# Masked-attention phase: shared-expert stages reordered against the router on the tensor, scalar and vector engines

A Trainium2 kernel in raw Bass, reviewed for correctness before it was run.

## The reference

~~~python
import numpy as np
import jax
import jax.numpy as jnp
def _softmax(x, axis=-1):
    return jax.nn.softmax(x, axis=axis)
def _gelu(x):
    return jax.nn.gelu(x, approximate=True)
def _silu(x):
    return jax.nn.silu(x)
def _sigmoid(x):
    return jax.nn.sigmoid(x)
def _layernorm(x, axis=-1, eps=1e-05):
    m = jnp.mean(x, axis=axis, keepdims=True)
    v = jnp.var(x, axis=axis, keepdims=True)
    return (x - m) / jnp.sqrt(v + eps)
def _scatter_add(tgt, idx, src, axis=0):
    return tgt.at[idx].add(src)
def _segment_sum(src, seg, n):
    return jax.ops.segment_sum(src, seg, n)
kernel_name = 'mk_xattn_ffn_d2_seqx_r8_625b05'
def setup_inputs(seed: int=0):
    np.random.seed(seed)
    _w = jnp.asarray
    def _rec_inputs():
        import jax
        import jax.numpy as jnp
        _rk = jax.random.key(seed)
        x = -0.0003929 + 0.9999 * jax.random.normal(jax.random.fold_in(_rk, 1), (32, 64, 256), jnp.float32)
        _lenS = 64 - jax.random.randint(jax.random.fold_in(_rk, 7), (32,), 0, max(1, 64 // 4) + 1, jnp.int32)
        _lenS2 = 64 - jax.random.randint(jax.random.fold_in(_rk, 8), (32,), 0, max(1, 64 // 4) + 1, jnp.int32)
        _ctx_2048P = jax.random.normal(jax.random.fold_in(_rk, 11), (32, 16, 256), jnp.float32)
        _ctx_2048c = jax.random.dirichlet(jax.random.fold_in(_rk, 511), 0.3 * jnp.ones((16,), jnp.float32), (32, 64))
        _ctx_2048t = jnp.einsum('bsk,bkd->bsd', _ctx_2048c, _ctx_2048P)
        _ctx_2048t = _ctx_2048t * jax.lax.rsqrt(jnp.mean(jnp.square(_ctx_2048t)) + 1e-12) * 0.953939
        ctx_2048 = 2.81802e-05 + 1.00001 * (_ctx_2048t + 0.3 * jax.random.normal(jax.random.fold_in(_rk, 611), (32, 64, 256), jnp.float32))
        _validS = jnp.arange(64)[None, :] < _lenS[:, None]
        _validS2 = jnp.arange(64)[None, :] < _lenS2[:, None]
        _causal = jnp.tril(jnp.ones((64, 64), dtype=bool))
        mask_BxS2_bk0 = jnp.logical_not(jnp.broadcast_to(_validS2[:, :], (32, 64)))
        return (x, ctx_2048, mask_BxS2_bk0)
    x, ctx_2048, mask_BxS2_bk0 = _rec_inputs()
    def _L0_xattn_setup():
        import jax, jax.numpy as jnp
        import numpy as np
        NUM_HEADS = 8
        def _proj(W, x):
            return jnp.einsum('oi,bin->bon', W, x)
        def _split_heads(x, h):
            B, D, N = x.shape
            return x.reshape(B, D, h, N // h).transpose(2, 0, 1, 3)
        def _mha(XQ, XK, XV, Wq, Wk, Wv, Wo):
            B, D, N = XQ.shape
            h = NUM_HEADS
            Nh = N // h
            q = _split_heads(_proj(Wq, XQ), h)
            k = _split_heads(_proj(Wk, XK), h)
            v = _split_heads(_proj(Wv, XV), h)
            scores = jnp.einsum('hbdn,hben->hbde', q, k) / jnp.sqrt(jnp.asarray(Nh, q.dtype))
            p = jax.nn.softmax(scores, axis=-1)
            out = jnp.einsum('hbde,hben->hbdn', p, v)
            attn_heads = out.transpose(1, 2, 0, 3).reshape(B, D, N)
            return _proj(Wo, XQ - attn_heads)
        key = jax.random.key(seed)
        ks = jax.random.split(key, 7)
        B, D, N = (16, 64, 256)
        sc = 1.0 / np.sqrt(D)
        return {'X_Query': jax.random.normal(ks[0], (B, D, N), jnp.float32), 'X_Key': jax.random.normal(ks[1], (B, D, N), jnp.float32), 'X_Value': jax.random.normal(ks[2], (B, D, N), jnp.float32), 'W_q': jax.random.normal(ks[3], (D, D), jnp.float32) * sc, 'W_k': jax.random.normal(ks[4], (D, D), jnp.float32) * sc, 'W_v': jax.random.normal(ks[5], (D, D), jnp.float32) * sc, 'W_o': jax.random.normal(ks[6], (D, D), jnp.float32) * sc}
    _L0_xattn_all = _L0_xattn_setup()
    _L0_xattn_in = {k: v for k, v in _L0_xattn_all.items() if k in ('W_q', 'W_k', 'W_v', 'W_o')}
    del _L0_xattn_all
    def _L0_ffn_setup():
        import jax, jax.numpy as jnp
        import numpy as np
        E, K, D, INTER, SH_INTER = (16, 2, 256, 176, 352)
        ROUTE_SCALE = 1.0
        def _moe_forward(x, gate_w, w1, b1, w2, b2, w3, b3, sw1, sb1, sw2, sb2, sw3, sb3):
            shape = x.shape
            xt = x.reshape(-1, shape[-1])
            T = xt.shape[0]
            probs = jax.nn.softmax((xt @ gate_w.T).astype(jnp.float32), axis=-1)
            topw, topi = jax.lax.top_k(probs, K)
            weights = (topw * ROUTE_SCALE).astype(x.dtype)
            cw = jnp.zeros((T, E), x.dtype).at[jnp.arange(T)[:, None], topi].add(weights)
            def step(acc, p):
                W1, B1, W2, B2, W3, B3, wcol = p
                h = jax.nn.silu(xt @ W1.T + B1) * (xt @ W3.T + B3)
                return (acc + wcol[:, None] * (h @ W2.T + B2), None)
            y, _ = jax.lax.scan(step, jnp.zeros_like(xt), (w1, b1, w2, b2, w3, b3, cw.T))
            z = jax.nn.silu(xt @ sw1.T + sb1) * (xt @ sw3.T + sb3) @ sw2.T + sb2
            return (y + z).reshape(shape)
        key = jax.random.key(seed)
        k = jax.random.split(key, 14)
        s = jnp.float32(0.02)
        return {'x': jax.random.normal(k[0], (2, 64, D), jnp.float32), 'gate_w': jax.random.normal(k[1], (E, D), jnp.float32) * s, 'w1': jax.random.normal(k[2], (E, INTER, D), jnp.float32) * s, 'b1': jax.random.normal(k[3], (E, INTER), jnp.float32) * s, 'w2': jax.random.normal(k[4], (E, D, INTER), jnp.float32) * s, 'b2': jax.random.normal(k[5], (E, D), jnp.float32) * s, 'w3': jax.random.normal(k[6], (E, INTER, D), jnp.float32) * s, 'b3': jax.random.normal(k[7], (E, INTER), jnp.float32) * s, 'sw1': jax.random.normal(k[8], (SH_INTER, D), jnp.float32) * s, 'sb1': jax.random.normal(k[9], (SH_INTER,), jnp.float32) * s, 'sw2': jax.random.normal(k[10], (D, SH_INTER), jnp.float32) * s, 'sb2': jax.random.normal(k[11], (D,), jnp.float32) * s, 'sw3': jax.random.normal(k[12], (SH_INTER, D), jnp.float32) * s, 'sb3': jax.random.normal(k[13], (SH_INTER,), jnp.float32) * s}
    _L0_ffn_all = _L0_ffn_setup()
    _L0_ffn_in = {k: v for k, v in _L0_ffn_all.items() if k in ('gate_w', 'w1', 'b1', 'w2', 'b2', 'w3', 'b3', 'sw1', 'sb1', 'sw2', 'sb2', 'sw3', 'sb3')}
    del _L0_ffn_all
    def _L1_xattn_setup():
        import jax, jax.numpy as jnp
        import numpy as np
        key = jax.random.key(seed)
        k1, k2, k3 = jax.random.split(key, 3)
        B, S, D, M = (8, 256, 256, 128)
        hidden_states = jax.random.normal(k1, (B, S, D), dtype=jnp.float32)
        memory_tokens = jax.random.normal(k2, (B, M, D), dtype=jnp.float32)
        memory_mask = jax.random.randint(k3, (B, M), 0, 2).astype(jnp.bool_)
        return {'hidden_states': hidden_states, 'memory_tokens': memory_tokens, 'memory_mask': memory_mask}
    _L1_xattn_all = _L1_xattn_setup()
    _L1_xattn_in = {k: v for k, v in _L1_xattn_all.items() if k in ()}
    del _L1_xattn_all
    def _L1_ffn_setup():
        import jax, jax.numpy as jnp
        import numpy as np
        HID = 256
        N_EXP = 32
        F_EXP = 96
        TOP_K = 6
        F_SH = 192
        B, S = (1, 128)
        key = jax.random.key(seed)
        ks = jax.random.split(key, 8)
        s = 0.02
        return {'hidden_states': jax.random.normal(ks[0], (B, S, HID), dtype=jnp.float32), 'gate_w': jax.random.normal(ks[1], (HID, N_EXP), dtype=jnp.float32) * s, 'wg': jax.random.normal(ks[2], (N_EXP, HID, F_EXP), dtype=jnp.float32) * s, 'wu': jax.random.normal(ks[3], (N_EXP, HID, F_EXP), dtype=jnp.float32) * s, 'wd': jax.random.normal(ks[4], (N_EXP, F_EXP, HID), dtype=jnp.float32) * s, 'sg': jax.random.normal(ks[5], (HID, F_SH), dtype=jnp.float32) * s, 'su': jax.random.normal(ks[6], (HID, F_SH), dtype=jnp.float32) * s, 'sd': jax.random.normal(ks[7], (F_SH, HID), dtype=jnp.float32) * s}
    _L1_ffn_all = _L1_ffn_setup()
    _L1_ffn_in = {k: v for k, v in _L1_ffn_all.items() if k in ('gate_w', 'wg', 'wu', 'wd', 'sg', 'su', 'sd')}
    del _L1_ffn_all
    return {'x': x, 'ctx_2048': ctx_2048, 'mask_BxS2_bk0': mask_BxS2_bk0, 'L0_xattn_W_q': _L0_xattn_in['W_q'], 'L0_xattn_W_k': _L0_xattn_in['W_k'], 'L0_xattn_W_v': _L0_xattn_in['W_v'], 'L0_xattn_W_o': _L0_xattn_in['W_o'], 'L0_ffn_gate_w': _L0_ffn_in['gate_w'], 'L0_ffn_w1': _L0_ffn_in['w1'], 'L0_ffn_b1': _L0_ffn_in['b1'], 'L0_ffn_w2': _L0_ffn_in['w2'], 'L0_ffn_b2': _L0_ffn_in['b2'], 'L0_ffn_w3': _L0_ffn_in['w3'], 'L0_ffn_b3': _L0_ffn_in['b3'], 'L0_ffn_sw1': _L0_ffn_in['sw1'], 'L0_ffn_sb1': _L0_ffn_in['sb1'], 'L0_ffn_sw2': _L0_ffn_in['sw2'], 'L0_ffn_sb2': _L0_ffn_in['sb2'], 'L0_ffn_sw3': _L0_ffn_in['sw3'], 'L0_ffn_sb3': _L0_ffn_in['sb3'], 'L1_ffn_gate_w': _L1_ffn_in['gate_w'], 'L1_ffn_wg': _L1_ffn_in['wg'], 'L1_ffn_wu': _L1_ffn_in['wu'], 'L1_ffn_wd': _L1_ffn_in['wd'], 'L1_ffn_sg': _L1_ffn_in['sg'], 'L1_ffn_su': _L1_ffn_in['su'], 'L1_ffn_sd': _L1_ffn_in['sd']}
def reference(x, ctx_2048, mask_BxS2_bk0, L0_xattn_W_q, L0_xattn_W_k, L0_xattn_W_v, L0_xattn_W_o, L0_ffn_gate_w, L0_ffn_w1, L0_ffn_b1, L0_ffn_w2, L0_ffn_b2, L0_ffn_w3, L0_ffn_b3, L0_ffn_sw1, L0_ffn_sb1, L0_ffn_sw2, L0_ffn_sb2, L0_ffn_sw3, L0_ffn_sb3, L1_ffn_gate_w, L1_ffn_wg, L1_ffn_wu, L1_ffn_wd, L1_ffn_sg, L1_ffn_su, L1_ffn_sd):
    import jax
    import jax.numpy as jnp
    def _L0_xattn_ref(X_Query, X_Key, X_Value, W_q, W_k, W_v, W_o):
        import jax, jax.numpy as jnp
        import numpy as np
        NUM_HEADS = 8
        def _proj(W, x):
            return jnp.einsum('oi,bin->bon', W, x)
        def _split_heads(x, h):
            B, D, N = x.shape
            return x.reshape(B, D, h, N // h).transpose(2, 0, 1, 3)
        def _mha(XQ, XK, XV, Wq, Wk, Wv, Wo):
            B, D, N = XQ.shape
            h = NUM_HEADS
            Nh = N // h
            q = _split_heads(_proj(Wq, XQ), h)
            k = _split_heads(_proj(Wk, XK), h)
            v = _split_heads(_proj(Wv, XV), h)
            scores = jnp.einsum('hbdn,hben->hbde', q, k) / jnp.sqrt(jnp.asarray(Nh, q.dtype))
            p = jax.nn.softmax(scores, axis=-1)
            out = jnp.einsum('hbde,hben->hbdn', p, v)
            attn_heads = out.transpose(1, 2, 0, 3).reshape(B, D, N)
            return _proj(Wo, XQ - attn_heads)
        return _mha(X_Query, X_Key, X_Value, W_q, W_k, W_v, W_o)
    def _L0_ffn_ref(x, gate_w, w1, b1, w2, b2, w3, b3, sw1, sb1, sw2, sb2, sw3, sb3):
        import jax, jax.numpy as jnp
        import numpy as np
        E, K, D, INTER, SH_INTER = (16, 2, 256, 176, 352)
        ROUTE_SCALE = 1.0
        def _moe_forward(x, gate_w, w1, b1, w2, b2, w3, b3, sw1, sb1, sw2, sb2, sw3, sb3):
            shape = x.shape
            xt = x.reshape(-1, shape[-1])
            T = xt.shape[0]
            probs = jax.nn.softmax((xt @ gate_w.T).astype(jnp.float32), axis=-1)
            topw, topi = jax.lax.top_k(probs, K)
            weights = (topw * ROUTE_SCALE).astype(x.dtype)
            cw = jnp.zeros((T, E), x.dtype).at[jnp.arange(T)[:, None], topi].add(weights)
            def step(acc, p):
                W1, B1, W2, B2, W3, B3, wcol = p
                h = jax.nn.silu(xt @ W1.T + B1) * (xt @ W3.T + B3)
                return (acc + wcol[:, None] * (h @ W2.T + B2), None)
            y, _ = jax.lax.scan(step, jnp.zeros_like(xt), (w1, b1, w2, b2, w3, b3, cw.T))
            z = jax.nn.silu(xt @ sw1.T + sb1) * (xt @ sw3.T + sb3) @ sw2.T + sb2
            return (y + z).reshape(shape)
        return _moe_forward(x, gate_w, w1, b1, w2, b2, w3, b3, sw1, sb1, sw2, sb2, sw3, sb3)
    def _L1_xattn_ref(hidden_states, memory_tokens, memory_mask):
        import jax, jax.numpy as jnp
        import numpy as np
        B, S, D = hidden_states.shape
        scale = 1.0 / jnp.sqrt(jnp.asarray(D, hidden_states.dtype))
        scores = jnp.einsum('bsd,bmd->bsm', hidden_states, memory_tokens) * scale
        neg_inf = jnp.asarray(-1e+30, scores.dtype)
        scores = jnp.where(memory_mask[:, None, :], scores, neg_inf)
        attn = jax.nn.softmax(scores, axis=-1)
        readout = jnp.einsum('bsm,bmd->bsd', attn, memory_tokens)
        valid_b = jnp.any(memory_mask, axis=-1)
        out = jnp.where(valid_b[:, None, None], readout, jnp.zeros_like(readout))
        return out
    def _L1_ffn_ref(hidden_states, gate_w, wg, wu, wd, sg, su, sd):
        import jax, jax.numpy as jnp
        import numpy as np
        HID = 256
        N_EXP = 32
        F_EXP = 96
        TOP_K = 6
        F_SH = 192
        B, S = (1, 128)
        orig_shape = hidden_states.shape
        x = hidden_states.reshape(-1, HID)
        scores = jax.nn.sigmoid(x @ gate_w)
        topk_w, topk_i = jax.lax.top_k(scores, TOP_K)
        topk_w = topk_w / (jnp.sum(topk_w, axis=-1, keepdims=True) + 1e-20)
        combine = jnp.sum(jax.nn.one_hot(topk_i, N_EXP, dtype=topk_w.dtype) * topk_w[..., None], axis=1)
        g = jnp.einsum('td,edf->tef', x, wg)
        u = jnp.einsum('td,edf->tef', x, wu)
        act = jax.nn.silu(g) * u
        routed = jnp.einsum('tef,efd,te->td', act, wd, combine)
        routed = routed.reshape(orig_shape)
        shared = jax.nn.silu(hidden_states @ sg) * (hidden_states @ su) @ sd
        return routed + shared
    x = x + _L0_xattn_ref(_layernorm(x, axis=-1), ctx_2048, ctx_2048, L0_xattn_W_q, L0_xattn_W_k, L0_xattn_W_v, L0_xattn_W_o)
    x = x + _L0_ffn_ref(_layernorm(x, axis=-1), L0_ffn_gate_w, L0_ffn_w1, L0_ffn_b1, L0_ffn_w2, L0_ffn_b2, L0_ffn_w3, L0_ffn_b3, L0_ffn_sw1, L0_ffn_sb1, L0_ffn_sw2, L0_ffn_sb2, L0_ffn_sw3, L0_ffn_sb3)
    x = x + _L1_xattn_ref(_layernorm(x, axis=-1), ctx_2048, mask_BxS2_bk0)
    x = x + _L1_ffn_ref(_layernorm(x, axis=-1), L1_ffn_gate_w, L1_ffn_wg, L1_ffn_wu, L1_ffn_wd, L1_ffn_sg, L1_ffn_su, L1_ffn_sd)
    return x
_drawn_inputs = setup_inputs
def setup_inputs(seed=0):
    import zlib
    import numpy as np
    out = dict(_drawn_inputs(seed))
    spreads = {}
    factors = {'L0_ffn_gate_w': 8.0,
     'L0_ffn_w1': 8.0,
     'L0_ffn_b1': 8.0,
     'L0_ffn_w2': 8.0,
     'L0_ffn_b2': 8.0,
     'L0_ffn_w3': 8.0,
     'L0_ffn_b3': 8.0,
     'L0_ffn_sw1': 4.486,
     'L0_ffn_sb1': 8.0,
     'L0_ffn_sw2': 4.414,
     'L0_ffn_sb2': 4.354,
     'L0_ffn_sw3': 4.417,
     'L0_ffn_sb3': 8.0,
     'L1_ffn_gate_w': 8.0,
     'L1_ffn_wg': 8.0,
     'L1_ffn_wu': 8.0,
     'L1_ffn_wd': 8.0,
     'L1_ffn_sg': 6.37,
     'L1_ffn_su': 6.221,
     'L1_ffn_sd': 6.206}
    for name, (base, spread) in spreads.items():
        noise = np.random.default_rng([zlib.crc32(name.encode()), seed]).standard_normal(out[name].shape)
        drawn = base * np.exp(spread * noise) if base else spread * noise
        out[name] = jnp.asarray(drawn.astype(out[name].dtype))
    for name, factor in factors.items():
        out[name] = (out[name] * factor).astype(out[name].dtype)
    return out
~~~

## The kernel before

This version passed the check below.

Parts that the change does not touch are left out, as marked.

~~~python
import concourse.bass as bass
from concourse import mybir
from contextlib import ExitStack
F32 = mybir.dt.float32
BF16 = mybir.dt.bfloat16
U32 = mybir.dt.uint32
I32 = mybir.dt.int32
U8 = mybir.dt.uint8
ALU = mybir.AluOpType
ACT = mybir.ActivationFunctionType
AX_X = mybir.AxisListType.X
P = 128
B, S, D = 32, 64, 256
TOKENS = B * S
NT = TOKENS // P
DC = D // P
HEADS, HD = 8, 32
HC = HEADS // DC
EPS = 1e-5
DEST = D
WEIGHT = D + 1
ROW = D + 2
LIST = TOKENS + P
RING = 8
TAB_PAD = 8
# ... lines 26 to 35 left out
LAYERS = [
# ... lines 37 to 70 left out
class Phase:
    def __init__(self, nc):
        self.nc, self.taken = nc, []
    def take(self, name):
        self.taken.append(self.nc.alloc_semaphore(name))
# ... lines 76 to 80 left out
def program(nc, a, out):
    ctx = ExitStack()
    with ctx:
        def sb(name, shape, dt=F32):
            return ctx.enter_context(nc.sbuf_tensor(name, shape, dt))
        def sem(name):
            return nc.alloc_semaphore(name)
# ... lines 88 to 111 left out
        m.bank = [ctx.enter_context(nc.psum_tensor(f"bank{i}", [P, 512], F32)) for i in range(6)]
        m.pair = ctx.enter_context(nc.psum_tensor("banks6_7", [P, 2, 512], F32))
        m.lists = [nc.dram_tensor(f"lists{l.n}", (l.list_rows, ROW), F32, kind="Internal").ap() for l in LAYERS]
        m.res = [nc.dram_tensor(f"results{l.n}", (l.out_rows, D), F32, kind="Internal").ap() for l in LAYERS]
# ... lines 116 to 121 left out
        with nc.sbuf_tensor("bias_in", [P, 16 * 352], F32) as m.bias_in:
# ... lines 123 to 155 left out
def setup(nc, m, a):
    ctx = ExitStack()
    with ctx:
# ... lines 159 to 163 left out
        it = ctx.enter_context(nc.sbuf_tensor("iota_tmp", [P, 6 * 32 + 1], I32))
# ... lines 165 to 213 left out
Q, H = 0, 1
class Norms:
    def __init__(self, nc, ctx, m, name, h_lag):
        sb = lambda n, shape: ctx.enter_context(nc.sbuf_tensor(f"{name}_{n}", [P, 2] + shape, F32))
# ... lines 218 to 227 left out
    def sides(self, u, j):
        return [side for side in (Q, H) if exists(self.tile(u, j, side)[0], NT)]
# ... lines 230 to 232 left out
def norm_mean(nc, dve, m, n, u, j):
    for side in n.sides(u, j):
        dve.wait_ge(n.s_stats[side], n.tile(u, j, side)[0] + 1)
        hold(dve, m)
        nc.vector.bn_aggr(n.mv[:, j % 2, side, :], n.stats[:, j % 2, side, :]).then_inc(n.s_mv[side], 1)
def norm_var(nc, dve, m, n, u, j):
    for side in n.sides(u, j):
        dve.wait_ge(n.s_mv[side], n.tile(u, j, side)[0] + 1)
    if n.sides(u, j):
        nc.vector.tensor_scalar(n.var[:, j % 2, :], n.mv[:, j % 2, :, 1], EPS, None, ALU.add).then_inc(n.s_var, 1)
def norm_rstd(nc, pool, m, n, u, j):
# ... lines 244 to 246 left out
    for side in n.sides(u, j):
        wait_reuse(pool, n.s_out[side], n.tile(u, j, side)[0], 2)
# ... lines 249 to 255 left out
def norm_apply(nc, act, m, n, u, j, side, x, readers):
    t, b = n.tile(u, j, side)
# ... lines 258 to 265 left out
class Router:
    def __init__(self, nc, ctx, m, l, bank):
        e, k = l.experts, l.top
        name = f"route{l.n}"
        sb = lambda n, shape, dt=F32: ctx.enter_context(nc.sbuf_tensor(f"{name}_{n}", [P, 2] + shape, dt))
# ... lines 271 to 276 left out
        self.cwT = ctx.enter_context(nc.sbuf_tensor(f"{name}_weightsT", [17, 2, P], F32))
# ... lines 278 to 282 left out
        self.cum = ctx.enter_context(nc.sbuf_tensor(f"{name}_chosen_before", [P, e], BF16))
# ... lines 284 to 297 left out
        tb = lambda n, shape, dt=F32: ctx.enter_context(nc.sbuf_tensor(f"{name}_{n}", shape, dt))
# ... lines 299 to 459 left out
TABLE_STEPS = 11
# ... lines 461 to 494 left out
class Shared:
    def __init__(self, nc, ctx, m, l):
# ... lines 497 to 500 left out
        self.act = ctx.enter_context(nc.sbuf_tensor(f"{name}_tanh", [P, 2, self.chunks, P], F32))
        self.hid = ctx.enter_context(nc.sbuf_tensor(f"{name}_hidden", [P, 2, self.chunks, P], F32))
# ... lines 503 to 505 left out
        if l.bias:
            self.biased = ctx.enter_context(nc.sbuf_tensor(f"{name}_gates", [P, 2, self.chunks, P], F32))
    def places(self, bank):
        return bank[0:self.l.shared[0][1], 0:self.chunks * P].rearrange("p (c n) -> p c n", c=self.chunks)
def shared_pe_in(nc, pe, m, s, r, t, b):
    wait_reuse(pe, s.s_hid, t, 1, s.groups)
    wait_reuse(pe, s.s_x, t, 1)
# ... lines 513 to 517 left out
    last.then_inc(s.s_gu, 1)
def shared_act(nc, act, m, s, t, b):
    act.wait_ge(s.s_gu, t + 1)
    wait_reuse(act, s.s_hid, t, 2, s.groups)
# ... lines 522 to 527 left out
    else:
        fs = s.l.shared[0][1]
        nc.scalar.activation(s.act[0:fs, b, :, :], s.places(s.gates), ACT.Tanh, scale=0.5).then_inc(s.s_act, 1)
def shared_dve_silu(nc, dve, m, s, t, b):
    dve.wait_ge(s.s_act, t + 1)
    rows = slice(0, P if s.l.bias else s.l.shared[0][1])
    gates = s.biased[:, b, :, :] if s.l.bias else s.places(s.gates)
    nc.vector.scalar_tensor_tensor(s.act[rows, b, :, :], s.act[rows, b, :, :], 1.0, gates, ALU.add, ALU.mult).then_inc(s.s_silu, 1)
def shared_dve_hidden(nc, dve, m, s, t, b):
    wait_reuse(dve, s.s_z, t, 2)
    dve.wait_ge(s.s_silu, t + 1)
# ... lines 539 to 542 left out
    else:
        fs = s.l.shared[0][1]
        nc.vector.tensor_tensor(s.hid[0:fs, b, :, :], s.act[0:fs, b, :, :], s.places(s.ups), ALU.mult).then_inc(s.s_hid, 1)
def shared_pe_out(nc, pe, m, s, r, t, b):
    l = s.l
    pe.wait_ge(s.s_hid, (t + 1) * s.groups)
# ... lines 549 to 563 left out
def attend_heads(nc, m, a):
    l = LAYERS[0]
    ctx = ExitStack()
    with ctx:
        def sb(name, shape, dt=F32):
            return ctx.enter_context(nc.sbuf_tensor(name, shape, dt))
# ... lines 570 to 575 left out
        r = Router(nc, ctx, m, l, h_ps)
        sh = Shared(nc, ctx, m, l)
        qT = sb("qT", [P, 2, DC, 2, S])
        kB = sb("kB", [P, 2, DC, 2, HC, S])
# ... lines 580 to 592 left out
        BH = P // HC
        small = small_loads(m, a)
        m.small_count = len(small)
        with nc.Block() as block:
            @block.tensor
            def _(pe):
# ... lines 599 to 642 left out
                def step(u, j):
# ... lines 644 to 660 left out
                    if exists(t4, NT):
                        shared_pe_out(nc, pe, m, sh, r, t4, b4)
                    if exists(t, NT):
                        scores(t, b)
                    if exists(t3, NT):
                        router_pe_rank(nc, pe, m, r, t3, b3)
                        shared_pe_in(nc, pe, m, sh, r, t3, b3)
                    if exists(t3, NT):
                        router_pe_weights(nc, pe, m, r, t3, b3)
# ... lines 670 to 675 left out
            def _(act):
# ... lines 677 to 701 left out
                def apply(u, j, side, readers):
                    if side in n.sides(u, j):
                        norm_apply(nc, act, m, n, u, j, side, token_rows(m, n.tile(u, j, side)[0]), readers)
                def step(u, j):
# ... lines 706 to 709 left out
                    if exists(t4, NT):
                        router_act_weights(nc, act, m, r, sh.s_z, t4, b4)
                        if isinstance(t4, int) and t4 == 0:
                            act.wait_ge(s_halved, 1)
                        shared_act(nc, act, m, sh, t4, b4)
                    if exists(t1, NT):
                        keep_probsT(t1, b1)
                    if exists(t3, NT):
                        first_small(act, m, t3)
                        router_act_hT(nc, act, m, r, sh.s_gu, t3, b3)
                    if exists(t, NT):
                        keep_qk(t, b)
# ... lines 722 to 750 left out
            def _(dve):
# ... lines 752 to 773 left out
                def step(u, j):
# ... lines 775 to 785 left out
                    if exists(t4, NT):
                        shared_dve_silu(nc, dve, m, sh, t4, b4)
                    if exists(t2, NT):
                        dve.wait_ge(s_x1, t2 + 1)
# ... lines 790 to 792 left out
                    if exists(t4, NT):
                        shared_dve_hidden(nc, dve, m, sh, t4, b4)
                    norm_shift(nc, dve, m, n, u, j)
                    if exists(t3, NT):
# ... lines 797 to 813 left out
                    if exists(t4, NT):
                        shared_dve_add(nc, dve, m, sh, t4)
                    if exists(t3, NT):
                        router_dve_weights0(nc, dve, m, r, t3, b3, u3, 1)
# ... lines 818 to 823 left out
                def halve():
# ... lines 825 to 827 left out
                    v.tensor_scalar(m.sw_out[1][:, :, :], m.sw_out[1][:, :, :], 0.5, None, ALU.mult).then_inc(s_halved, 1)
                v.memset(sh.act[:, :, :, :], 0.0)
                v.memset(sh.biased[:, :, :, :], 0.0)
                v.memset(n.mv[:, :, :, :], 1.0)
                for op in (v.memset(kB[:, :, :, :, :, :], 0.0), v.memset(vB[:, :, :, :, :], 0.0)):
# ... lines 833 to 863 left out
def experts(nc, m, l):
    ctx = ExitStack()
    with ctx:
        def sb(name, shape, dt=F32):
            return ctx.enter_context(nc.sbuf_tensor(f"moe{l.n}_{name}", shape, dt))
# ... lines 869 to 874 left out
        xT, hT = sb("rowsT", [P, 2, DC, P]), sb("hiddenT", [fc, 2, kc, P])
        gu, sil, hid = sb("gate_up", [P, 2, 2 * f]), sb("silu", [P, 2, f]), sb("hidden", [P, 2, f])
        s_in, s_out = [sem(f"rows_in{i}") for i in range(RING)], [sem(f"rows_out{i}") for i in range(RING)]
        s_xT_ps, s_xT, s_gu_ps, s_gu = sem("rowsT_ps"), sem("rowsT_sb"), sem("gate_up_ps"), sem("gate_up_sb")
# ... lines 879 to 881 left out
        with nc.Block() as block:
# ... lines 883 to 982 left out
            def _(dve):
                v = nc.vector
                def add_bias(t, k, e):
                    dve.wait_ge(s_gu_ps, t + 1)
                    wait_reuse(dve, s_hid, t, 2)
                    v.tensor_tensor(gu[:, k % 2, :], gu_ps[k % 2][:, 0:2 * f], m.bias_in[:, bass.ds(e * (2 * f), 2 * f)], ALU.add).then_inc(s_gu, 1)
                def hidden(t, k):
                    dve.wait_ge(s_sil, t + 1)
                    wait_reuse(dve, s_hT_ps, t, 2)
                    up = gu[:, k % 2, f:2 * f] if l.bias else gu_ps[k % 2][:, f:2 * f]
                    v.tensor_tensor(hid[:, k % 2, :], up, sil[:, k % 2, :], ALU.mult).then_inc(s_hid, 1)
                def keep_places(t, k, r):
                    dve.wait_ge(s_in[k], (r + 1) * 16)
                    if not isinstance(t, int) or t >= RING:
                        dve.wait_ge(s_out[k], r * 16)
                    v.tensor_copy(dest[:, k, :], rows[:, k, DEST:DEST + 1].bitcast(I32)).then_inc(s_dest, 1)
                def keep_hiddenT(t, k):
                    dve.wait_ge(s_hT_ps, t + 1)
                    wait_reuse(dve, s_y_ps, t, 2)
                    v.tensor_copy(hT[:, k % 2, :, :], hT_ps[k % 2][0:fc, 0:kc * P].rearrange("p (c n) -> p c n", c=kc)).then_inc(s_hT, 1)
                def scale(t, k, r):
                    dve.wait_ge(s_y_ps, t + 1)
                    if not isinstance(t, int) or t >= RING:
                        dve.wait_ge(s_out[k], r * 16)
                    v.tensor_scalar(y[:, k, :], y_ps[k % 2][:, 0:D], rows[:, k, WEIGHT:ROW], None, ALU.mult).then_inc(s_y, 1)
                def step(u, j, e=None):
                    p1, q1, _r = tile_of(u, j, -1, RING)
                    p2, q2, r2 = tile_of(u, j, -2, RING)
                    p3, q3, r3 = tile_of(u, j, -3, RING)
                    if exists(p1, n) and l.bias:
                        add_bias(p1, q1, e[0])
                    if exists(p2, n):
                        keep_hiddenT(p2, q2)
                        keep_places(p2, q2, r2)
                    if exists(p1, n):
                        hidden(p1, q1)
                    if exists(p3, n) and not l.bias:
                        scale(p3, q3, r3)
                if l.bias:
                    dve.wait_ge(m.sem_weights[l.n], weights_count(l))
                    pipeline(dve, step, n, RING, 0, 3,
                             lambda i, count: table_values(nc, m, mybir.EngineType.DVE, 0, i - 1, count, l.experts - 1))
                else:
                    pipeline(dve, step, n, RING, 0, 3)
            @block.gpsimd
            def _(pool):
                def send(u, j):
                    t, k, _r = tile_of(u, j, 0, RING)
                    if not exists(t, n):
                        return
                    pool.wait_ge(s_y, t + 1)
                    pool.wait_ge(s_dest, t + 1)
                    hold(pool, m)
                    pool.indirect_dma_start(m.res[l.n][:, :], bass.IndirectOffsetOnAxis(ap=dest[:, k, :].bitcast(U32), axis=0),
                                            y[:, k, :], None, bounds_check=l.out_rows - 1, oob_is_err=False).then_inc(s_out[k], 16)
                pipeline(pool, send, n, RING, 0, 0)
                for k in range(RING):
                    pool.wait_ge(s_out[k], 16 * (n // RING))
def attend_masked(nc, m, a):
    l0, l = LAYERS
    ctx = ExitStack()
    with ctx:
        def sb(name, shape, dt=F32):
            return ctx.enter_context(nc.sbuf_tensor("masked_" + name, shape, dt))
        def sem(name):
            return m.phase.take("masked_" + name)
        qT_ps, kT_ps, s_ps, pT_ps, o_ps, h_ps = m.bank
        n = Norms(nc, ctx, m, "norm1", 1)
        r = Router(nc, ctx, m, l, h_ps)
        sh = Shared(nc, ctx, m, l)
        res = sb("results", [P, 2, l0.top * D])
        qT, kT, pT = sb("qT", [P, 2, D]), sb("kT", [P, 2, D]), sb("probsT", [P, 2, P])
        sm, pr = sb("scores", [P, 2, S]), sb("probs", [P, 2, P])
        negmax, sums, rec = sb("neg_row_max", [P, 2, 1]), sb("row_sum", [P, 2, 1]), sb("recip", [P, 2, 1])
        keep, fill, valid = sb("keep", [P, NT, S]), sb("fill", [P, NT, S]), sb("valid", [P, NT])
        ctxt, val = sb("context", [P, 2, D]), sb("values", [P, 2, D])
        s_ctx, s_val = [sem("context_even"), sem("context_odd")], [sem("values_even"), sem("values_odd")]
        s_init, s_mask = sem("zeroed"), sem("mask_steps")
        s_res = [sem("results_even"), sem("results_odd")]
        s_add, s_sum = sem("first_added"), sem("all_added")
        s_qT, s_qT_sb, s_kT_sb, s_sc, s_sm, s_filled, s_max, s_exp = (
            sem("qT_ps"), sem("qT_sb"), sem("kT_sb"), sem("scores_ps"), sem("scores_sb"), sem("scores_filled"), sem("row_max"), sem("probs_done"))
        s_rec, s_valid, s_pT, s_pT_sb, s_o, s_x = sem("recip_done"), sem("scale_done"), sem("probsT_ps"), sem("probsT_sb"), sem("out_ps"), sem("x_done")
        with nc.Block() as block:
            @block.sync
            def _(sp):
                def load_results(t, b):
                    wait_reuse(sp, s_sum, t, 2)
                    sp.dma_start(res[:, b, :], m.res[0][bass.ds(t * (P * l0.top), P * l0.top), :].rearrange("(p k) d -> p (k d)", k=l0.top)).then_inc(s_res[b], 16)
                def load_context(t, b):
                    wait_reuse(sp, s_qT, t, 2)
                    sp.dma_start(ctxt[:, b, :], a["ctx"][bass.ds(t * P, P), :]).then_inc(s_ctx[b], 16)
                def load_values(t, b):
                    wait_reuse(sp, s_o, t, 2)
                    sp.dma_start(val[:, b, :], a["ctx"][bass.ds(t * P, P), :]).then_inc(s_val[b], 16)
                def step(u, j):
                    t0, b0, _u = tile_of(u, j, 2)
                    t, b, _u = tile_of(u, j, 1)
                    t1, b1, _u = tile_of(u, j, 0)
                    if exists(t0, NT):
                        load_results(t0, b0)
                    if exists(t, NT):
                        load_context(t, b)
                    if exists(t1, NT):
                        load_values(t1, b1)
                        load_experts(sp, m, a, l, t1)
                pipeline(sp, step, NT, 2, 2, 0)
            @block.tensor
            def _(pe):
                mm = nc.tensor.matmul
                def turn(t, b, u):
                    pe.wait_ge(s_ctx[b], u * 16 + 16)
                    pe.wait_ge(n.s_out[Q], t + 1)
                    wait_reuse(pe, s_qT_sb, t, 1)
                    wait_reuse(pe, s_kT_sb, t, 1)
                    for c in range(DC):
                        nc.tensor.transpose(qT_ps[:, c * P:(c + 1) * P], n.out[Q][:, b, c * P:(c + 1) * P], m.ident[:, :])
                        last = nc.tensor.transpose(kT_ps[:, c * P:(c + 1) * P], ctxt[:, b, c * P:(c + 1) * P], m.ident[:, :])
                    last.then_inc(s_qT, 1)
                def scores(t, b):
                    pe.wait_ge(s_qT_sb, t + 1)
                    pe.wait_ge(s_kT_sb, t + 1)
                    wait_reuse(pe, s_sm, t, 1)
                    for batch in range(2):
                        rows = slice(64 * batch, 64 * batch + 64)
                        for c in range(DC):
                            cols = slice(c * P + 64 * batch, c * P + 64 * batch + 64)
                            last = mm(s_ps[rows, 0:S], qT[:, b, cols], kT[:, b, cols], start=(c == 0), stop=(c == DC - 1))
                    last.then_inc(s_sc, 1)
                def turn_probs(t, b):
                    pe.wait_ge(s_exp, t + 1)
                    wait_reuse(pe, s_pT_sb, t, 1)
                    nc.tensor.transpose(pT_ps[:, 0:P], pr[:, b, :], m.ident[:, :]).then_inc(s_pT, 1)
                def attend(t, b, u):
                    pe.wait_ge(s_val[b], u * 16 + 16)
                    pe.wait_ge(s_pT_sb, t + 1)
                    wait_reuse(pe, s_x, t, 1)
                    mm(o_ps[:, 0:D], pT[:, b, :], val[:, b, :], start=True, stop=True).then_inc(s_o, 1)
                def step(u, j):
                    t, b, u0 = tile_of(u, j, 0)
                    t1, b1, u1 = tile_of(u, j, -1)
                    t2, b2, _u = tile_of(u, j, -2)
                    t3, b3, _u = tile_of(u, j, -3)
                    if exists(t, NT):
                        turn(t, b, u0)
                    if exists(t3, NT):
                        shared_pe_in(nc, pe, m, sh, r, t3, b3)
                    if exists(t, NT):
                        scores(t, b)
                    if exists(t1, NT):
                        turn_probs(t1, b1)
                    if exists(t2, NT):
                        router_pe_transpose(nc, pe, m, r, n.out[H], n.s_out[H], t2, b2)
                    if exists(t1, NT):
                        attend(t1, b1, u1)
                    if exists(t2, NT):
                        router_pe_logits(nc, pe, m, r, t2, b2)
                    if exists(t3, NT):
                        shared_pe_out(nc, pe, m, sh, r, t3, b3)
                    if exists(t2, NT):
                        router_pe_rank(nc, pe, m, r, t2, b2)
                pe.wait_ge(s_init, 1)
                pipeline(pe, step, NT, 2, 0, 3)
                router_pe_tables(nc, pe, m, r)
            @block.scalar
            def _(act):
                copy = lambda o, i: nc.scalar.activation(o, i, ACT.Copy)
                def keep_qT(t, b):
                    act.wait_ge(s_qT, t + 1)
                    wait_reuse(act, s_sc, t, 2)
                    copy(qT[:, b, :], qT_ps[:, 0:D]).then_inc(s_qT_sb, 1)
                def exps(t, b):
                    act.wait_ge(s_max, t + 1)
                    wait_reuse(act, s_pT, t, 2)
                    wait_reuse(act, s_valid, t, 2)
                    for batch in range(2):
                        rows = slice(64 * batch, 64 * batch + 64)
                        last = nc.scalar.activation(pr[rows, b, 64 * batch:64 * batch + 64], sm[rows, b, :], ACT.Exp,
                                                    bias=negmax[rows, b, :], accum_out=sums[rows, b, :])
                    last.then_inc(s_exp, 1)
                def keep_kT(t, b):
                    wait_reuse(act, s_sc, t, 2)
                    copy(kT[:, b, :], kT_ps[:, 0:D]).then_inc(s_kT_sb, 1)
                def keep_pT(t, b):
                    act.wait_ge(s_pT, t + 1)
                    wait_reuse(act, s_o, t, 2)
                    copy(pT[:, b, :], pT_ps[:, 0:P]).then_inc(s_pT_sb, 1)
                def apply(u, j, side, readers):
                    if side in n.sides(u, j):
                        norm_apply(nc, act, m, n, u, j, side, token_rows(m, n.tile(u, j, side)[0]), readers)
                def step(u, j):
                    t, b, _u = tile_of(u, j, 0)
                    t1, b1, _u = tile_of(u, j, -1)
                    t2, b2, u2 = tile_of(u, j, -2)
                    t3, b3, _u = tile_of(u, j, -3)
                    if exists(t, NT):
                        keep_qT(t, b)
                        keep_kT(t, b)
                    if exists(t1, NT):
                        keep_pT(t1, b1)
                    if exists(t2, NT):
                        router_act_hT(nc, act, m, r, sh.s_gu, t2, b2)
                    if exists(t3, NT):
                        shared_act(nc, act, m, sh, t3, b3)
                    if exists(t, NT):
                        exps(t, b)
                    if exists(t2, NT):
                        router_act_rows(nc, act, m, r, n.out[H], t2, b2, u2)
                        router_act_exps(nc, act, m, r, t2, b2)
                    apply(u, j, Q, [s_qT])
                    apply(u, j, H, [r.s_hT_ps, r.s_rows])
                act.wait_ge(s_init, 1)
                pipeline(act, step, NT, 2, 1, 3)
            @block.gpsimd
            def _(pool):
                def step(u, j):
                    t3, b3, _u = tile_of(u, j, -3)
                    half = l.top // 2
                    if exists(t3, NT):
                        router_pool_send(nc, pool, m, r, t3, b3, range(half))
                    norm_rstd(nc, pool, m, n, u, j)
                    if exists(t3, NT):
                        router_pool_send(nc, pool, m, r, t3, b3, range(half, l.top))
                pipeline(pool, step, NT, 2, 1, 3)
                for b in range(2):
                    pool.wait_ge(r.s_sent[b], 16 * l.top * NT // 2)
            @block.vector
            def _(dve):
                v = nc.vector
                def add_first(t, b, u):
                    dve.wait_ge(s_res[b], u * 16 + 16)
                    v.tensor_tensor(token_rows(m, t), token_rows(m, t), res[:, b, 0:D], ALU.add).then_inc(s_add, 1)
                def add_second(t, b):
                    dve.wait_ge(s_add, t + 1)
                    v.tensor_tensor(token_rows(m, t), token_rows(m, t), res[:, b, D:2 * D], ALU.add).then_inc(s_sum, 1)
                def scale_scores(t, b):
                    dve.wait_ge(s_sc, t + 1)
                    wait_reuse(dve, s_exp, t, 2)
                    v.scalar_tensor_tensor(sm[:, b, :], s_ps[:, 0:S], float(D) ** -0.5, keep[:, bass.ds(t, 1), :].rearrange("p o s -> p (o s)"),
                                           ALU.mult, ALU.mult).then_inc(s_sm, 1)
                def fill_scores(t, b):
                    dve.wait_ge(s_sm, t + 1)
                    v.tensor_tensor(sm[:, b, :], sm[:, b, :], fill[:, bass.ds(t, 1), :].rearrange("p o s -> p (o s)"), ALU.add).then_inc(s_filled, 1)
                def max_scores(t, b):
                    dve.wait_ge(s_filled, t + 1)
                    v.tensor_reduce(negmax[:, b, :], sm[:, b, :], AX_X, ALU.max, negate=True).then_inc(s_max, 1)
                def recip_sums(t, b):
                    dve.wait_ge(s_exp, t + 1)
                    v.reciprocal(rec[:, b, :], sums[:, b, :]).then_inc(s_rec, 1)
                def drop_masked(t, b):
                    dve.wait_ge(s_rec, t + 1)
                    v.tensor_tensor(rec[:, b, :], rec[:, b, :], valid[:, bass.ds(t, 1)], ALU.mult).then_inc(s_valid, 1)
                def residual(t, b):
                    dve.wait_ge(s_valid, t + 1)
                    dve.wait_ge(s_o, t + 1)
                    v.scalar_tensor_tensor(token_rows(m, t), o_ps[:, 0:D], rec[:, b, :], token_rows(m, t), ALU.mult, ALU.add).then_inc(s_x, 1)
                def step(u, j):
                    t0, b0, u0 = tile_of(u, j, 1)
                    t, b, _u = tile_of(u, j, 0)
                    t1, b1, _u = tile_of(u, j, -1)
                    t2, b2, u2 = tile_of(u, j, -2)
                    t3, b3, _u = tile_of(u, j, -3)
                    t4, b4, _u = tile_of(u, j, -4)
                    following, now, before, routed, hidden, added = (exists(k, NT) for k in (t0, t, t1, t2, t3, t4))
                    if added:
                        shared_dve_add(nc, dve, m, sh, t4)
                    if following:
                        add_first(t0, b0, u0)
                    if before:
                        recip_sums(t1, b1)
                    if following:
                        add_second(t0, b0)
                    if before:
                        drop_masked(t1, b1)
                    if now:
                        scale_scores(t, b)
                    if following:
                        dve.wait_ge(s_sum, t0 + 1)
                        norm_stats(nc, dve, m, n, u, j, Q, token_rows(m, t0))
                    if now:
                        fill_scores(t, b)
                    if before:
                        residual(t1, b1)
                    if now:
                        max_scores(t, b)
                    if routed:
                        router_dve_logits(nc, dve, m, r, t2, b2)
                    if hidden:
                        shared_dve_silu(nc, dve, m, sh, t3, b3)
                    if before:
                        dve.wait_ge(s_x, t1 + 1)
                        norm_stats(nc, dve, m, n, u, j, H, token_rows(m, t1))
                    if routed:
                        router_dve_top(nc, dve, m, r, t2, b2)
                    if hidden:
                        shared_dve_hidden(nc, dve, m, sh, t3, b3)
                    norm_mean(nc, dve, m, n, u, j)
                    if routed:
                        router_dve_index(nc, dve, m, r, t2, b2)
                    norm_var(nc, dve, m, n, u, j)
                    if routed:
                        router_dve_onehot(nc, dve, m, r, t2, b2)
                        router_dve_dest(nc, dve, m, r, t2, b2, u2)
                        router_dve_chosen(nc, dve, m, r, t2, b2)
                        router_dve_weights1(nc, dve, m, r, t2, b2, u2, 0)
                    norm_shift(nc, dve, m, n, u, j)
                    if routed:
                        router_dve_weights1(nc, dve, m, r, t2, b2, u2, 1)
                        router_dve_place(nc, dve, m, r, t2, b2)
                        router_dve_weights1(nc, dve, m, r, t2, b2, u2, 2)
                        router_dve_place_of_choice(nc, dve, m, r, t2, b2)
                        router_dve_weights1(nc, dve, m, r, t2, b2, u2, 3)
                    if routed:
                        router_dve_weights1(nc, dve, m, r, t2, b2, u2, 4)
                        router_dve_slot(nc, dve, m, r, t2, b2, u2)
                    if routed:
                        router_dve_weights1(nc, dve, m, r, t2, b2, u2, 5)
                v.memset(n.mv[:, :, :, :], 1.0)
                v.memset(pr[:, :, :], 0.0).then_inc(s_init, 1)
                v.tensor_scalar(keep[:, :, :], m.mask8[:, :, :], 1.0, None, ALU.mult).then_inc(s_mask, 1)
                dve.wait_ge(s_mask, 1)
                v.tensor_scalar(fill[:, :, :], keep[:, :, :], -1.0, 1e30, ALU.add, ALU.mult)
                v.tensor_reduce(valid[:, :], keep[:, :, :], AX_X, ALU.max).then_inc(s_mask, 1)
                dve.wait_ge(s_mask, 2)
                v.memset(r.cum[:, :], 0.0).then_inc(r.s_cum, 1)
                pipeline(dve, step, NT, 2, 1, 4)
                router_dve_tables(nc, dve, m, r)
def finish(nc, m, out):
    l = LAYERS[1]
    ctx = ExitStack()
    with ctx:
        def sem(name):
            return m.phase.take("finish_" + name)
        res = ctx.enter_context(nc.sbuf_tensor("finish_results", [P, 2, l.top * D], F32))
        part = ctx.enter_context(nc.sbuf_tensor("finish_sums", [P, 2, 3 * D], F32))
        s_res = [sem("results_even"), sem("results_odd")]
        s_a, s_b, s_c, s_d = sem("six_to_three"), sem("three_to_two"), sem("two_to_one"), sem("summed")
        s_out = sem("stored")
        with nc.Block() as block:
            @block.sync
            def _(sp):
                def load(u, j):
                    t, b, _u = tile_of(u, j, 0)
                    if not exists(t, NT):
                        return
                    wait_reuse(sp, s_a, t, 2)
                    sp.dma_start(res[:, b, :], m.res[1][bass.ds(t * (P * l.top), P * l.top), :].rearrange("(p k) d -> p (k d)", k=l.top)).then_inc(s_res[b], 16)
                pipeline(sp, load, NT, 2, 0, 0)
            @block.vector
            def _(dve):
                v = nc.vector
                def step(u, j):
                    t, b, r = tile_of(u, j, 0)
                    if not exists(t, NT):
                        return
                    xt = m.x[:, bass.ds(t, 1), :].rearrange("p o n -> p (o n)")
                    dve.wait_ge(s_res[b], r * 16 + 16)
                    v.tensor_tensor(part[:, b, :], res[:, b, 0:3 * D], res[:, b, 3 * D:6 * D], ALU.add).then_inc(s_a, 1)
                    dve.wait_ge(s_a, t + 1)
                    v.tensor_tensor(xt, xt, part[:, b, 0:D], ALU.add).then_inc(s_b, 1)
                    v.tensor_tensor(part[:, b, D:2 * D], part[:, b, D:2 * D], part[:, b, 2 * D:3 * D], ALU.add).then_inc(s_c, 1)
                    dve.wait_ge(s_b, t + 1)
                    dve.wait_ge(s_c, t + 1)
                    v.tensor_tensor(xt, xt, part[:, b, D:2 * D], ALU.add).then_inc(s_d, 1)
                pipeline(dve, step, NT, 2, 0, 0)
            @block.scalar
            def _(act):
                with act.Fori(0, NT) as t:
                    act.wait_ge(s_d, t + 1)
                    act.dma_start(out.rearrange("(t p) d -> p t d", p=P)[:, bass.ds(t, 1), :], m.x[:, bass.ds(t, 1), :]).then_inc(s_out, 16)
                act.wait_ge(s_out, 16 * NT)
def kernel(**inputs):
    import numpy as np
    import concourse.bacc as bacc
    from concourse.bass_utils import run_bass_kernel_spmd as run
    i = {k: np.asarray(v) for k, v in inputs.items()}
    lay = np.ascontiguousarray
    arrays = {
        "x": lay(i["x"].reshape(TOKENS, D)),
        "ctx": lay(i["ctx_2048"].reshape(TOKENS, D)),
        "mask": lay(i["mask_BxS2_bk0"]),
        "w_att": lay(np.concatenate([i[f"L0_xattn_W_{w}"].T for w in "qkvo"], 1)),
        "gate0": lay(i["L0_ffn_gate_w"].T),
        "w13": lay(np.concatenate([i["L0_ffn_w1"], i["L0_ffn_w3"]], 1).transpose(2, 0, 1).reshape(D, -1)),
        "b13": lay(np.concatenate([i["L0_ffn_b1"], i["L0_ffn_b3"]], 1).reshape(-1)),
        "w2": lay(i["L0_ffn_w2"].transpose(2, 0, 1).reshape(176, -1)),
        "b2aug": lay(np.concatenate([i["L0_ffn_b2"], i["L0_ffn_sb2"][None]], 0)),
        "sw13": lay(np.concatenate([i["L0_ffn_sw1"], i["L0_ffn_sw3"]], 0).T),
        "sb13": lay(np.stack([i["L0_ffn_sb1"], i["L0_ffn_sb3"]], 1)),
        "sw2": lay(i["L0_ffn_sw2"].T),
        "gate1": lay(i["L1_ffn_gate_w"]),
        "wgu": lay(np.concatenate([i["L1_ffn_wg"], i["L1_ffn_wu"]], 2).transpose(1, 0, 2).reshape(D, -1)),
        "wd": lay(i["L1_ffn_wd"].transpose(1, 0, 2).reshape(96, -1)),
        "sgu": lay(np.concatenate([i["L1_ffn_sg"], i["L1_ffn_su"]], 1)),
        "sd": lay(i["L1_ffn_sd"]),
    }
    nc = bacc.Bacc("TRN2", target_bir_lowering=False, num_devices=1)
    a = {k: nc.dram_tensor(f"in_{k}", v.shape, mybir.dt.from_np(v.dtype), kind="ExternalInput").ap()
         for k, v in arrays.items()}
    out = nc.dram_tensor("out_x", (TOKENS, D), F32, kind="ExternalOutput").ap()
    program(nc, a, out)
    r = run(nc, [{f"in_{k}": v for k, v in arrays.items()}], core_ids=[0])
    return r.results[0]["out_x"].reshape(B, S, D)
~~~

## The change

In `attend_masked`, the shared expert of tile t-3 is issued later in each software-pipeline step, so the latency-critical attention and router work of newer tiles goes first on each engine. The tensor engine runs the gate/up matmuls after the router logits and the down projection after the rank matmul. The scalar engine runs the tanh after the softmax exponentials and the routed-row copy. The vector engine uses the SiLU and hidden product to fill gaps in the serial chain of router weight and placement steps. Arithmetic, buffers and semaphore counts are meant to stay as they were.

~~~diff
--- before.py
+++ after.py
@@ -1124,10 +1124,8 @@
                     t2, b2, _u = tile_of(u, j, -2)
                     t3, b3, _u = tile_of(u, j, -3)
                     if exists(t, NT):
                         turn(t, b, u0)
-                    if exists(t3, NT):
-                        shared_pe_in(nc, pe, m, sh, r, t3, b3)
                     if exists(t, NT):
                         scores(t, b)
                     if exists(t1, NT):
                         turn_probs(t1, b1)
@@ -1137,11 +1135,13 @@
                         attend(t1, b1, u1)
                     if exists(t2, NT):
                         router_pe_logits(nc, pe, m, r, t2, b2)
                     if exists(t3, NT):
-                        shared_pe_out(nc, pe, m, sh, r, t3, b3)
+                        shared_pe_in(nc, pe, m, sh, r, t3, b3)
                     if exists(t2, NT):
                         router_pe_rank(nc, pe, m, r, t2, b2)
+                    if exists(t3, NT):
+                        shared_pe_out(nc, pe, m, sh, r, t3, b3)
                 pe.wait_ge(s_init, 1)
                 pipeline(pe, step, NT, 2, 0, 3)
                 router_pe_tables(nc, pe, m, r)
             @block.scalar
@@ -1181,14 +1181,15 @@
                     if exists(t1, NT):
                         keep_pT(t1, b1)
                     if exists(t2, NT):
                         router_act_hT(nc, act, m, r, sh.s_gu, t2, b2)
-                    if exists(t3, NT):
-                        shared_act(nc, act, m, sh, t3, b3)
                     if exists(t, NT):
                         exps(t, b)
                     if exists(t2, NT):
                         router_act_rows(nc, act, m, r, n.out[H], t2, b2, u2)
+                    if exists(t3, NT):
+                        shared_act(nc, act, m, sh, t3, b3)
+                    if exists(t2, NT):
                         router_act_exps(nc, act, m, r, t2, b2)
                     apply(u, j, Q, [s_qT])
                     apply(u, j, H, [r.s_hT_ps, r.s_rows])
                 act.wait_ge(s_init, 1)
@@ -1266,17 +1267,13 @@
                     if now:
                         max_scores(t, b)
                     if routed:
                         router_dve_logits(nc, dve, m, r, t2, b2)
-                    if hidden:
-                        shared_dve_silu(nc, dve, m, sh, t3, b3)
                     if before:
                         dve.wait_ge(s_x, t1 + 1)
                         norm_stats(nc, dve, m, n, u, j, H, token_rows(m, t1))
                     if routed:
                         router_dve_top(nc, dve, m, r, t2, b2)
-                    if hidden:
-                        shared_dve_hidden(nc, dve, m, sh, t3, b3)
                     norm_mean(nc, dve, m, n, u, j)
                     if routed:
                         router_dve_index(nc, dve, m, r, t2, b2)
                     norm_var(nc, dve, m, n, u, j)
@@ -1289,14 +1286,18 @@
                     if routed:
                         router_dve_weights1(nc, dve, m, r, t2, b2, u2, 1)
                         router_dve_place(nc, dve, m, r, t2, b2)
                         router_dve_weights1(nc, dve, m, r, t2, b2, u2, 2)
+                    if hidden:
+                        shared_dve_silu(nc, dve, m, sh, t3, b3)
+                    if routed:
                         router_dve_place_of_choice(nc, dve, m, r, t2, b2)
                         router_dve_weights1(nc, dve, m, r, t2, b2, u2, 3)
+                    if hidden:
+                        shared_dve_hidden(nc, dve, m, sh, t3, b3)
                     if routed:
                         router_dve_weights1(nc, dve, m, r, t2, b2, u2, 4)
                         router_dve_slot(nc, dve, m, r, t2, b2, u2)
-                    if routed:
                         router_dve_weights1(nc, dve, m, r, t2, b2, u2, 5)
                 v.memset(n.mv[:, :, :, :], 1.0)
                 v.memset(pr[:, :, :], 0.0).then_inc(s_init, 1)
                 v.tensor_scalar(keep[:, :, :], m.mask8[:, :, :], 1.0, None, ALU.mult).then_inc(s_mask, 1)
~~~

## The check

The check is the build for the chip, then a run in the instruction-level simulator with its race detector on. The run must end, and the outputs must be finite and agree with the reference within bounds. The ways it can end:

A. it passes
B. a data race: two accesses to the same memory (SBUF, PSUM or DRAM) that nothing orders, a PSUM bank conflict among them
C. a semaphore race: a wait that different increments can meet, or an increment or clear that is not ordered with a wait and can change what the wait sees
D. deadlock or hang: instructions wait on each other for ever, whether the build finds the cycle, the simulator stops, or the run times out
E. NaN or inf turns up in an output or on the way
F. wrong values: finite, but they differ from the reference by more than the check allows
G. a read of memory that was never written or still holds another tile's data, or an access out of bounds
H. the build refuses the kernel: no space, an operand or instruction that the hardware rules do not allow, or a check of the builder such as low-precision accumulation
I. the chip stops the program with an error

## The review, before the run

The moved calls carry their own waits, and each still runs once per tile. The risks are a new wait cycle, or an ordering that held only because of the old position.

**Wait cycle, step t (t1=t-1, t2=t-2, t3=t-3, t4=t-4).**
- PE `shared_pe_in(t3)` waits on `s_hid` and `s_x` of t4. `shared_dve_hidden(t4)` ran in vector step t-1. `shared_dve_add(t4)` opens vector step t and needs only `shared_pe_out(t4)`, the end of PE step t-1. Both are met.
- ACT `shared_act(t3)` needs `s_gu`, which now follows `router_pe_logits(t2)` on PE. The logits need `router_act_hT(t2)`, still ahead of `shared_act` on ACT.
- ACT `exps(t)` needs `max_scores(t)`, which precedes all router work on the vector engine.
- ACT `router_act_exps(t2)` now sits behind `shared_act(t3)`, hence behind `shared_pe_in(t3)`. PE issues that before `router_pe_rank(t2)`, so it does not wait for this step's selection.
- The vector engine reaches `router_dve_chosen(t2)` before its first `router_dve_weights1`, so the rank is released. `router_dve_place` follows the rank. `shared_dve_silu(t3)` follows `s_act`, `shared_dve_hidden(t3)` follows `s_silu`, and `shared_pe_out(t3)` follows `s_hid`. No edge points back.
- Drain, NT=16: step 18 runs the shared expert of tile 15 on PE, ACT and vector. `s_x` for tile 14 comes from vector step 18, and the add of tile 15 from step 19. The pipeline lags of 3 and 4 cover this.

**`hT`, the least certain place.** `router_act_hT(..., sh.s_gu, t2, b2)` waits on the shared matmuls before overwriting. The body is not shown. Depth 2 means waiting for tile t-4, done in the previous PE step. Depth 1 would wait for t3, which PE now issues after the logits that need this very copy: a deadlock. The `b2` argument and the router's `[P, 2] + shape` allocator point to depth 2. The next same-parity write, tile t-1 at step t+1, then waits for t3's `s_gu`.

**Router bank `h_ps`.** `router_pe_transpose(t2)` no longer follows `shared_pe_in`, which waited on `s_x`.
- At step 3, the old `shared_pe_in(0)` had no reuse waits at all, yet tile 1's transpose had to follow the vector read of tile 0's rank. The router must therefore order that itself.
- In later steps `shared_pe_out(t4)` at the end of PE step t-1 waits for `shared_dve_hidden(t4)`, now after `router_dve_place(t3)`. That adds a second ordering.
- The rank depends on `chosen`, which follows the logits read, so it does not need the old preceding `shared_pe_out`.

**Shared PSUM pair.** `shared_pe_in` waits for the previous hidden product and add. The projection waits for the current `s_hid`, after tanh, SiLU and product have read gates and ups. Moving the rank between them touches the router bank only.

**SBUF reuse.** The `sh.act` write waits on `s_hid` at distance 2, and the `sh.hid` write on `s_z` at distance 2. Both waits moved with their calls. `n.out[H]` is protected by `[r.s_hT_ps, r.s_rows]`, and the `apply` calls did not move. `pr`, `sums`, `negmax`, `qT`, `kT` and `pT` keep their explicit waits.

**Same-engine dependencies.** SiLU to hidden is guarded by `s_silu`. The `router_dve_weights1` calls keep the order 0 to 5. Top to index was already separated by `norm_mean`. An instruction in between is no wait, so their order rests on the router bodies, which are not shown.

**Counts.** No increment or threshold changes; each semaphore keeps its engine and tile order, so no new semaphore race appears.

**Build, numerics, bounds.** No new shapes, dtypes, operands or allocations. The same operations run on the same data. The `pr` and `n.mv` initialisations are untouched.

A 91%, B 3%, C 1%, D 3%, E 0.3%, F 0.7%, G 0.5%, H 0.4%, I 0.1%.

Forecast: A.

## The result

The version passed the check.

## An earlier try

An earlier version of this change deadlocked:

~~~text
DeadlockException: Deadlock detected!
simulate(): machine quiescent with 33 timeline(s) still parked — deadlock:
  core 0 I-5384: parked on DeviceAcquire { device: Engine { engine: PE, component: WAIT_STAGE }, role: OTHER, parts: DeviceParts { mask: 65535, mode: 0 } }
  core 0 I-5384: parked on SemWait { wait: SyncWait { sync_type: semaphore, id: 148, ant_name: Some("shared1_hidden_done"), wait_mode: sem_ge_imm, wait_value: Some(1), wait_reg: None }, receive_overhead_ns: 29 }
  core 0 I-5385: parked on DeviceAcquire { device: Engine { engine: PE, component: WAIT_STAGE }, role: OTHER, parts: DeviceParts { mask: 65535, mode: 0 } }
  core 0 I-5386: parked on DeviceAcquire { device: Engine { engine: PE, component: WAIT_STAGE }, role: OTHER, parts: DeviceParts { mask: 65535, mode: 0 } }
  core 0 I-5387: parked on DeviceAcquire { device: Engine { engine: PE, component: WAIT_STAGE }, role: OTHER, parts: DeviceParts { mask: 65535, mode: 0 } }
  core 0 I-5389: parked on DeviceAcquire { device: Engine { engine: PE, component: WAIT_STAGE }, role: OTHER, parts: DeviceParts { mask: 65535, mode: 0 } }
[cut]
~~~

From that version to this one:

~~~diff
--- before.py
+++ after.py
@@ -1131,22 +1131,22 @@
                         turn_probs(t1, b1)
                     if exists(t2, NT):
                         router_pe_transpose(nc, pe, m, r, n.out[H], n.s_out[H], t2, b2)
                     if exists(t1, NT):
                         attend(t1, b1, u1)
                     if exists(t2, NT):
                         router_pe_logits(nc, pe, m, r, t2, b2)
                     if exists(t3, NT):
                         shared_pe_in(nc, pe, m, sh, r, t3, b3)
-                    if exists(t3, NT):
-                        shared_pe_out(nc, pe, m, sh, r, t3, b3)
                     if exists(t2, NT):
                         router_pe_rank(nc, pe, m, r, t2, b2)
+                    if exists(t3, NT):
+                        shared_pe_out(nc, pe, m, sh, r, t3, b3)
                 pe.wait_ge(s_init, 1)
                 pipeline(pe, step, NT, 2, 0, 3)
                 router_pe_tables(nc, pe, m, r)
             @block.scalar
             def _(act):
                 copy = lambda o, i: nc.scalar.activation(o, i, ACT.Copy)
                 def keep_qT(t, b):
                     act.wait_ge(s_qT, t + 1)
                     wait_reuse(act, s_sc, t, 2)
~~~

## Which parts matter

Each of these was run through the same check:

- the change without its part at lines 1128 to 1129 (from `if exists(t3, NT):`) of the kernel before: failed with a data race ("PsumBankConflict: PSUM bank conflict (core 0): Activation READ(banks6_7) and the earlier PE WRITE(banks6_7) both use PSUM bank 6, partitions 0-31, and nothing orders them: the earlier instruction is PE instruction #1233 and engine Activation is only synchronized with PE instructions through #1225. Two engines may not access one 2048-byte PSUM bank within the same 32-partition quadrant at the same time, reads included and whether or not their bytes overlap (here partitions 0-95 on PE and 0-95 on Activation): the bank is one single-ported RAM per partition")
- the change without its part at lines 1141 to 1144 (from `shared_pe_out(nc, pe, m, sh, r, t3, b3)`) of the kernel before: deadlocked ("DeadlockException: Deadlock detected! / simulate(): machine quiescent with 35 timeline(s) still parked — deadlock: /   core 0 I-5376: parked on DeviceAcquire { device: Engine { engine: PE, component: WAIT_STAGE }, role: OTHER, parts: DeviceParts { mask: 65535, mode: 0 } }")
- the change without its part at lines 1185 to 1191 (from `if exists(t3, NT):`) of the kernel before: passed the check

## Why

**Rank before projection on the tensor engine.** This is the place the earlier try decides. There the tensor engine's order was `shared_pe_in(t3)`, `shared_pe_out(t3)`, `router_pe_rank(t2)`. The vector engine's order was `router_dve_chosen(t2)`, `router_dve_place(t2)`, `shared_dve_silu(t3)`, `shared_dve_hidden(t3)`.

The projection, ahead of the rank on its engine, waits for the hidden product: `pe.wait_ge(s.s_hid, (t + 1) * s.groups)`. The hidden product stands behind the placement on the vector engine. The placement needs the rank, which stands behind the projection. That closes a cycle.

The first step holding both stages is step 3, with t3=0 and t2=1. The parked tensor instruction waits on `shared1_hidden_done` with `wait_value: Some(1)`, which is the first tile's threshold if `groups` is 1. `shared_pe_in` of tile 1 would use the same number, but it comes later on the same engine.

The only difference to this version is that `router_pe_rank` now precedes `shared_pe_out`, and it passes. The vector end of the cycle is not in the printed tool text and the placement's wait is in lines left out, so that edge is inferred. In the kernel before, projection before rank was safe because `shared_dve_hidden(t3)`, though behind `router_dve_top(t2)`, preceded `router_dve_chosen(t2)` and `router_dve_place(t2)`.

**One gate/up write per tile into the PSUM pair.** `last.then_inc(s.s_gu, 1)` matches `act.wait_ge(s.s_gu, t + 1)` only if the matmuls run once per tile. Without the removal at lines 1128 to 1129, they run twice. The first call releases the scalar engine's read. The second passes the same reuse waits and writes bank 6 again. The run reports exactly such a pair: an Activation read and an unordered PE write, both on partitions 0-95. It shows the need for one call, not for this particular position.

**The part at lines 1141 to 1144.** Leaving it out removes `shared_pe_in` from the tensor program altogether and leaves the projection before the rank. `s_gu` then never advances, so `shared_act` cannot pass. The late `shared_dve_hidden` would close the earlier try's cycle as well. This run does not separate the two reasons.

**The scalar engine's move.** Without it the kernel still passes, so correctness does not need it. In the new position, `router_act_exps(t2)` stands behind `shared_act(t3)`, which needs `shared_pe_in(t3)`. The tensor engine issues that before the rank, and of this step's scalar work the logits it follows appear to need `router_act_hT(t2)`, which comes earlier (their body is not shown).

**The `hT` reuse wait.** `router_act_hT(nc, act, m, r, sh.s_gu, t2, b2)` comes before the logits, and the shared matmuls of t3 now follow the logits. If that wait asked for t3's own `s_gu`, and the logits read this copy, the step could not proceed. The pass rules that out.

**Shared buffers.** Silu to hidden is ordered by `dve.wait_ge(s.s_silu, t + 1)`. Hidden to projection is ordered by `s_hid`. The buffers `s.act` and `s.hid` keep their distance-2 reuse waits, which moved with the calls.

**Not settled.** The vector engine's moves were not left out one by one, so the need for them is not run. How the router bank orders tile t2's transpose after the previous rank's read lies in lines left out; the pass only shows that no race was found. No timing is shown for any version.

## On a chip

The pass leaves open the speed, on which nothing is shown. At step 17 the move also leaves `router_dve_logits`, `router_dve_top` and `router_dve_index` of tile 15 with no other call that issues a vector instruction between them: the Trainium skill, "VectorE: DVE Perf Modes", measures that a vector operation can read stale data when the one just before it wrote that data and no semaphore stands between them. Whether the left-out router bodies carry such waits, and whether the race detector would report a missing one, is not shown, so a chip run should compare tile 15's routing with care (from the code; not run).

## The review in hindsight

The forecast was right. What decided it was the walk through the vector order: "`router_dve_place` follows the rank. `shared_dve_silu(t3)` follows `s_act`, `shared_dve_hidden(t3)` follows `s_silu`, and `shared_pe_out(t3)` follows `s_hid`. No edge points back."

It did not say that this chain holds only because the rank precedes the projection. "Moving the rank between them touches the router bank only" is true of the banks, but does not say that with this vector order the swap is required, as the earlier try shows. The least trust went to `hT`; the pass shows that the feared deadlock does not occur, though it does not show the depth itself.

One reason does not carry the order: "Top to index was already separated by `norm_mean`." An instruction in between is no wait, and `norm_mean` itself waits on `s_stats`, for the `norm_stats` calls that stand before top. That function loops over `n.sides(u, j)`. The `norm_stats` calls pair side Q with t0 and side H with t1. At step 17 these are tiles 18 and 16, and neither exists, while t2=15 and t3=14 do. `norm_mean` then issues nothing, and the moved `shared_dve_hidden` of tile 14 had been the only call between top and index that issued anything. The order must come from the left-out router bodies, at this step as at the others.

## What to carry to other kernels

When work that another engine waits for is moved later on its own engine, list what now stands before it there, and check that nothing those earlier instructions need sits, on another engine, behind a wait for the moved work. Here, moving the hidden product behind the placement forced the rank ahead of the projection. When a call is moved, confirm that it still occurs exactly once per tile: a second copy lets the first one's semaphore release a reader while the second still writes the PSUM bank.
